# A change to a kernel

A Trainium2 kernel in Tile. Each change is traced through the code before it is run; then its result is given, and at the end why.

## The kernel

This version passes the check below.

~~~python
from contextlib import ExitStack, nullcontext
import concourse.bass as bass
import concourse.tile as tile
from concourse import mybir
from concourse.masks import make_identity
from concourse._compat import with_exitstack
F32 = mybir.dt.float32
F16 = mybir.dt.float16
BF = mybir.dt.bfloat16
I32 = mybir.dt.int32
U32 = mybir.dt.uint32
AF = mybir.ActivationFunctionType
ALU = mybir.AluOpType
AX = mybir.AxisListType
PSUM = bass.MemoryType.PSUM
P = 128
NCK = 8
LB = P * NCK
NE = 14
XS = 256.0
HS = 4096.0
WS = 4096.0
class Stream:
    def __init__(self, gen, n):
        self.gen, self.n, self.done, self.alive = gen, float(n), 0, True
    def step(self):
        try:
            next(self.gen)
            self.done += 1
        except StopIteration:
            self.alive = False
def merge(streams):
    streams = [s for s in streams if s is not None]
    while True:
        live = [s for s in streams if s.alive]
        if not live:
            return
        min(live, key=lambda s: s.done / s.n).step()
@with_exitstack
def mamba_moe_kernel(
    ctx: ExitStack,
    tc: tile.TileContext,
    x,
    in_w,
    conv_w,
    conv_b,
    norm_w,
    out_w,
    dt_bias,
    a_log,
    d_skip,
    router_w,
    rms_w,
    w1,
    w2,
    rms_ws,
    w1s,
    w2s,
    out,
    segs=None,
):
    nc = tc.nc
    NB = x.shape[0]
    if segs is None:
        segs = [NB // 2, NB - NB // 2]
    seg_lo = [sum(segs[:i]) for i in range(len(segs))]
    seg_of = [i for i, n in enumerate(segs) for _ in range(n)]
    xf = x.rearrange("b l d -> (b l) d")
    of = out.rearrange("b l d -> (b l) d")
    def pool(name, bufs, **kw):
        return ctx.enter_context(tc.tile_pool(name=name, bufs=bufs, **kw))
    cp = pool("const", 1)
    sp = pool("work", 2)
    pp = pool("ps", 1, space=PSUM)
    def psbig(name):
        return pp.tile([P, 2, 512], F32, tag="big", name=name, bufs=1)
    def psm(name):
        return pp.tile([P, 512], F32, tag="m", name=name, bufs=3)
    def mm(o, l, r, start=True, stop=True):
        return nc.tensor.matmul(o, lhsT=l, rhs=r, start=start, stop=stop)
    class Order:
        cur = None
        group = []
        prev = []
    def table(kind, bi):
        ins = bi.ins
        if Order.cur != kind:
            Order.prev, Order.group, Order.cur = Order.group, [], kind
        info = mybir.DependencyInfo(mybir.DependencyClass.NoSync, mybir.DependencyReason.DATA)
        deps = Order.prev if not Order.group else Order.group[:1]
        for d in deps:
            tc.add_manual_dep(ins, d.name, info, reason="activation table order")
        Order.group.append(ins)
        return bi
    def silu(o, i, scale=1.0):
        return table("S", nc.scalar.activation(o, i, AF.Silu, scale=scale))
    def exp(o, i, scale=1.0):
        return table("E", nc.scalar.activation(o, i, AF.Exp, scale=scale))
    ident = cp.tile([P, P], F32, name="ident")
    make_identity(nc, ident)
    cmask = sp.tile([P, P], F32, tag="cq", name="cmask", bufs=3)
    nc.gpsimd.memset(cmask, 1.0)
    nc.gpsimd.affine_select(out=cmask, in_=cmask, compare_op=ALU.is_ge, fill=0.0, base=0, pattern=[[1, P]], channel_multiplier=-1)
    tri_i = cp.tile([P, P], BF, name="tri_i")
    nc.vector.tensor_copy(tri_i, cmask)
    tri_s = cp.tile([P, P], BF, name="tri_s")
    nc.vector.tensor_tensor(tri_s, cmask, ident, ALU.subtract)
    ident_b = cp.tile([P, P], BF, name="ident_b")
    nc.vector.tensor_copy(ident_b, ident)
    negm = cp.tile([P, 4, P], BF, name="negm")
    nc.gpsimd.memset(negm, 0.0)
    nc.gpsimd.affine_select(out=negm, in_=negm, compare_op=ALU.is_ge, fill=-30000.0, base=0, pattern=[[0, 4], [1, P]], channel_multiplier=-1)
    ones = cp.tile([P, P], BF, name="ones")
    nc.vector.memset(ones, 1.0)
    def selector(name, shape, pattern, off):
        t = cp.tile(shape, BF, name=name)
        nc.gpsimd.memset(t, 0.0)
        for s in range(3):
            nc.gpsimd.affine_select(out=t, in_=t, compare_op=ALU.not_equal, fill=1.0, base=-off - 4 * s, pattern=pattern, channel_multiplier=1)
        return t
    NR = 36
    sel_i = selector("sel_i", [NR, 4, P], [[-1, 4], [0, P]], 0)
    sel_j = selector("sel_j", [NR, 4, P], [[-1, 4], [0, P]], 12)
    sel_e = selector("sel_e", [NR, 2, 2, 64], [[-2, 2], [-1, 2], [0, 64]], 24)
    wi_raw = sp.tile([P, 772], F32, tag="act", name="wi_raw", bufs=2)
    nc.sync.dma_start(wi_raw, in_w)
    wi_s = sp.tile([P, 772], F32, tag="act", name="wi_s", bufs=2)
    nc.scalar.activation(wi_s, wi_raw, AF.Copy, scale=WS)
    wi = cp.tile([P, 2, 772], F16, name="wi")
    nc.vector.tensor_copy(wi[:, 0, :], wi_s)
    nc.vector.tensor_tensor(wi[:, 1, :], wi_s, wi[:, 0, :], ALU.subtract)
    cw_raw = cp.tile([P, 4, 4], F32, name="cw_raw")
    for k in range(4):
        nc.scalar.dma_start(cw_raw[:, k, :], conv_w[k].rearrange("(c p) -> p c", p=P))
    cw = cp.tile([P, 4, 4], F32, name="cw")
    nc.vector.tensor_scalar_mul(cw, cw_raw, 1.0 / (XS * WS))
    cb = cp.tile([P, 4], F32, name="cb")
    nc.scalar.dma_start(cb, conv_b.rearrange("(c p) -> p c", p=P))
    dtb = cp.tile([P, 4], F32, name="dtb")
    nc.scalar.dma_start(dtb, dt_bias.partition_broadcast(P))
    alog = cp.tile([P, 4], F32, name="alog")
    nc.scalar.dma_start(alog, a_log.partition_broadcast(P))
    aneg = cp.tile([P, 4], F32, name="aneg")
    exp(aneg, alog)
    nc.vector.tensor_scalar_mul(aneg, aneg, -1.0)
    dvec = cp.tile([P, 2], F32, name="dvec")
    for h in range(4):
        nc.scalar.dma_start(dvec[(h % 2) * 64 : (h % 2) * 64 + 64, h // 2 : h // 2 + 1], d_skip[h : h + 1].partition_broadcast(64))
    nw = cp.tile([P, 2], F32, name="nw")
    nc.scalar.dma_start(nw, norm_w.rearrange("(c p) -> p c", p=P))
    wo = cp.tile([P, 2, P], F32, name="wo")
    nc.scalar.dma_start(wo, out_w.rearrange("(c p) m -> p c m", p=P))
    for q in range(2):
        nc.vector.tensor_scalar_mul(wo[:, q, :], wo[:, q, :], nw[:, q : q + 1])
    wr_s = cp.tile([P, NE], F32, name="wr_s")
    nc.scalar.dma_start(wr_s, router_w)
    nc.vector.tensor_scalar_mul(wr_s, wr_s, WS)
    wr = cp.tile([P, 2, NE], F16, name="wr")
    nc.vector.tensor_copy(wr[:, 0, :], wr_s)
    nc.vector.tensor_tensor(wr[:, 1, :], wr_s, wr[:, 0, :], ALU.subtract)
    rwr = cp.tile([P, NE + 2], F32, name="rwr")
    nc.scalar.dma_start(rwr[:, 0:NE], rms_w.rearrange("e d -> d e"))
    nc.scalar.dma_start(rwr[:, NE : NE + 2], rms_ws.rearrange("e d -> d e"))
    w1sh = cp.tile([P, 2, 2, 256], F16, name="w1sh")
    wdr = tc.dram_tile([NE * P, 512], F32, name="wdr")
    w2sh = cp.tile([P, 2, 2, P], F32, name="w2sh")
    nc.scalar.dma_start(w2sh, w2s.rearrange("e (k p) d -> p e k d", p=P))
    rw4 = cp.tile([P, NE + 2], F32, name="rw4")
    nc.vector.tensor_scalar_mul(rw4, rwr, WS)
    def split_w1(src, ie, hi, lo):
        t = sp.tile([P, 256], F32, tag="wp", name=f"wp{ie}", bufs=2)
        nc.sync.dma_start(t, src)
        nc.scalar.activation(t, t, AF.Copy, scale=rw4[:, ie : ie + 1])
        nc.scalar.copy(hi, t)
        nc.gpsimd.tensor_tensor(lo, t, hi, ALU.subtract)
    def prep_stream():
        for e in range(2):
            split_w1(w1s[e], NE + e, w1sh[:, e, 0, :], w1sh[:, e, 1, :])
            yield
        for e in range(NE):
            w = sp.tile([P, 512], F32, tag="wt", name=f"we{e}", bufs=8)
            wh = w[:, 0:256].bitcast(F16)
            split_w1(w1[e], e, wh[:, 0:256], wh[:, 256:512])
            nc.sync.dma_start(w[:, 256:512].rearrange("p (k d) -> p k d", d=P), w2[e].rearrange("(k p) d -> p k d", p=P))
            nc.sync.dma_start(wdr[e * P : (e + 1) * P, :], w)
            yield
    iota_i = cp.tile([P, NE], I32, name="iota_i")
    nc.gpsimd.iota(iota_i, pattern=[[1, NE]], base=0, channel_multiplier=0)
    iota_e = cp.tile([P, NE], F32, name="iota_e")
    nc.vector.tensor_copy(iota_e, iota_i)
    zrow = cp.tile([P, 256], F16, name="zrow")
    nc.gpsimd.memset(zrow, 0.0)
    slots = cp.tile([P, NB, 2, NCK], F32, name="slots")
    picks = cp.tile([P, NB, 2, NCK], F32, name="picks")
    gates = cp.tile([P, NB, 2, NCK], F32, name="gates")
    lall = cp.tile([P, 2, NCK, NE], F32, name="lall")
    mx8 = cp.tile([P, 2, NCK, 8], F32, name="mx8")
    magic = cp.tile([P, 16], I32, name="magic")
    nc.gpsimd.memset(magic, 0x5F3759DF)
    rtoks = [cp.tile([P, NCK, P], BF, name=f"rtok{i}") for i in range(1)]
    for r in rtoks:
        nc.gpsimd.memset(r, 0.0)
    xbufs, ybufs, caps, bases, ntls = [], [], [], [], []
    for i, n in enumerate(segs):
        ts_ = n * LB
        cap = ts_ + P
        nt = 2 * ts_ // P + NE
        nt += nt % 2
        nrow = NE * cap + (NE + 2) * P
        xb = tc.dram_tile([nrow, 256], F16, name=f"xbuf{i}")
        yb = tc.dram_tile([nt * P, P], F32, name=f"ybuf{i}")
        for k in range(NE + 2):
            z = nc.sync.dma_start(xb[NE * cap + k * P : NE * cap + (k + 1) * P, :], zrow)
            tc.add_to_no_dep_group(f"xb{i}", z.ins)
        xbufs.append(xb)
        ybufs.append(yb)
        caps.append(cap)
        ntls.append(nt)
        be = cp.tile([P, NE], F32, name=f"base{i}")
        nc.vector.tensor_scalar_mul(be, iota_e, float(cap))
        bases.append(be)
    resd = tc.dram_tile([NB * LB, P], F32, name="resd")
    def rsqrt(eng, y, a, n):
        t = sp.tile([P, 16], I32, tag="rsq_i", name="rsq_i", bufs=4)[:, 0:n]
        u = sp.tile([P, 16], F32, tag="rsq_u", name="rsq_u", bufs=4)[:, 0:n]
        nc.vector.tensor_scalar(t, a.bitcast(I32), 1, None, ALU.logical_shift_right)
        nc.vector.tensor_tensor(t, magic[:, 0:n], t, ALU.subtract)
        src = t.bitcast(F32)
        for k in range(3):
            eng.tensor_tensor(u, src, src, ALU.mult)
            eng.tensor_tensor(u, u, a, ALU.mult)
            eng.tensor_scalar(u, u, -0.5, 1.5, ALU.mult, ALU.add)
            eng.tensor_tensor(y, src, u, ALU.mult)
            src = y
    B = [dict() for _ in range(NB)]
    def st1a(b):
        d = B[b]
        xT = sp.tile([P, 2, 2, 4, P], F16, tag="xT", name=f"xT{b}", bufs=3)
        for h in range(2):
            xt = sp.tile([P, 512], F32, tag="cq", name=f"xt{b}_{h}", bufs=3)
            nc.sync.dma_start(
                xt.rearrange("p (c d) -> p c d", d=P), xf[b * LB + h * 512 : b * LB + (h + 1) * 512, :].rearrange("(c p) d -> p c d", p=P)
            )
            x16 = sp.tile([P, 2, 512], F16, tag="x16", name=f"x16_{b}_{h}", bufs=1)
            nc.scalar.activation(x16[:, 0, :], xt, AF.Copy, scale=XS)
            nc.vector.scalar_tensor_tensor(x16[:, 1, :], xt, XS, x16[:, 0, :], ALU.mult, ALU.subtract)
            nc.sync.dma_start_transpose(xT[:, h].rearrange("p s c d -> p (s c) d"), x16.rearrange("p s n -> p (s n)"))
            yield
        d["xT"] = xT
        yield
        pd = psm(f"pdt{b}")
        pdv = pd[:, 0:32].rearrange("p (c h) -> p c h", h=4)
        for c in range(NCK):
            for n, (i, j) in enumerate(((0, 0), (0, 1), (1, 0))):
                mm(pdv[:, c, :], xT[:, c // 4, i, c % 4, :], wi[:, j, 768:772], n == 0, n == 2)
        xd = sp.tile([P, NCK, 4], F32, tag="xd", name=f"xd{b}", bufs=2)
        nc.vector.scalar_tensor_tensor(xd, pdv, 1.0 / (XS * WS), dtb[:, None, :].to_broadcast([P, NCK, 4]), ALU.mult, ALU.add)
        d["xd"] = xd
        yield
    def soft(b):
        d = B[b]
        xd = d["xd"]
        shp = [P, NCK, 4]
        def t(n):
            return sp.tile(shp, F32, tag="sf_" + n, name=f"sf_{n}{b}", bufs=1)
        nab, u = t("nab"), t("u")
        nc.vector.scalar_tensor_tensor(nab, xd, -1.0, xd, ALU.mult, ALU.min)
        exp(u, nab)
        den, rec, s, s2, p = t("den"), t("rec"), t("s"), t("s2"), t("p")
        nc.vector.tensor_scalar_add(den, u, 2.0)
        nc.vector.reciprocal(rec, den)
        nc.vector.tensor_tensor(s, u, rec, ALU.mult)
        nc.vector.tensor_tensor(s2, s, s, ALU.mult)
        nc.vector.tensor_scalar_mul(p, s2, 1.0 / 15.0)
        for k in (13, 11, 9, 7, 5, 3):
            nc.vector.scalar_tensor_tensor(p, p, 1.0 / k, s2, ALU.add, ALU.mult)
        nc.vector.scalar_tensor_tensor(p, p, 1.0, s, ALU.add, ALU.mult)
        mpos = t("mpos")
        nc.vector.tensor_scalar_max(mpos, xd, 0.0)
        dt = sp.tile(shp, F32, tag="dt", name=f"dt{b}", bufs=2)
        nc.vector.scalar_tensor_tensor(dt, p, 2.0, mpos, ALU.mult, ALU.add)
        d["dt"] = dt
        a, r = t("a"), t("r")
        nc.vector.tensor_tensor(a, dt, aneg[:, None, :].to_broadcast(shp), ALU.mult)
        nc.vector.tensor_scalar_max(a, a, -104.0)
        a3 = sp.tile([P, 3, 32], BF, tag="a3", name=f"a3_{b}", bufs=2)
        af, rf = a.rearrange("p c h -> p (c h)"), r.rearrange("p c h -> p (c h)")
        nc.vector.tensor_copy(a3[:, 0, :], af)
        nc.vector.tensor_tensor(rf, af, a3[:, 0, :], ALU.subtract)
        nc.vector.tensor_copy(a3[:, 1, :], rf)
        nc.vector.tensor_tensor(a3[:, 2, :], rf, a3[:, 1, :], ALU.subtract)
        pc = psm(f"pcum{b}")
        for k, w in ((0, tri_i), (1, ones)):
            for n in range(3):
                mm(pc[:, k * 32 : k * 32 + 32], w, a3[:, n, :], n == 0, n == 2)
        cum, tot = (pc[:, k * 32 : k * 32 + 32].rearrange("p (c h) -> p c h", h=4) for k in range(2))
        k3 = sp.tile([P, 3, NCK, 4], F32, tag="k3", name=f"k3_{b}", bufs=1)
        nc.vector.tensor_copy(k3[:, 0], cum)
        nc.vector.tensor_scalar_mul(k3[:, 1], cum, -1.0)
        exp(k3[:, 2], cum)
        wd = t("wd")
        nc.vector.tensor_tensor(wd, tot, k3[:, 0], ALU.subtract)
        ew = sp.tile(shp, F32, tag="ew", name=f"ew{b}", bufs=2)
        exp(ew, wd)
        d["ew"] = ew
        et = sp.tile(shp, F32, tag="et", name=f"et{b}", bufs=2)
        exp(et, tot)
        d["et"] = et
        rt = rtoks[0]
        rv = rt[:, :, 0:NR].rearrange("p c (k s h) -> p s k c h", k=3, s=3)
        r3 = sp.tile([P, 3, NCK, 4], F32, tag="r3", name=f"r3_{b}", bufs=1)
        for k in range(3):
            nc.vector.tensor_copy(rv[:, 0, k], k3[:, k])
            nc.vector.tensor_tensor(r3[:, k], k3[:, k], rv[:, 0, k], ALU.subtract)
            nc.vector.tensor_copy(rv[:, 1, k], r3[:, k])
            nc.vector.tensor_tensor(rv[:, 2, k], r3[:, k], rv[:, 1, k], ALU.subtract)
        rT = sp.tile([P, NCK, P], BF, tag="rT", name=f"rT{b}", bufs=2)
        nc.sync.dma_start_transpose(rT, rt.rearrange("p c r -> p (c r)"))
        d["rT"] = rT
    def decay(b, c):
        d = B[b]
        rT = d["rT"]
        sg = pp.tile([P, 512], F32, tag="seg", name=f"seg{b}_{c}", bufs=1)
        mm(sg, ident_b, negm.rearrange("p h i -> p (h i)"), True, False)
        mm(sg, rT[0:NR, c, :], sel_j.rearrange("p h i -> p (h i)"), False, False)
        for h in range(4):
            mm(sg[:, h * P : (h + 1) * P], sel_i[:, h, :], rT[0:NR, c, :], False, h == 3)
        dm = sp.tile([P, 4, P], F32, tag="dm", name=f"dm{b}_{c}", bufs=8)
        exp(dm.rearrange("p h i -> p (h i)"), sg)
        d.setdefault("D", {})[c] = dm
    def gate_exp(b):
        t = sp.tile([P, NCK, NE], F32, tag="gl", name=f"gl{b}", bufs=1)
        nc.vector.tensor_tensor(t, lall[:, b % 2], mx8[:, b % 2, :, 0:1].to_broadcast([P, NCK, NE]), ALU.subtract)
        exp(t, t)
        z = sp.tile([P, NCK], F32, tag="gz", name=f"gz{b}", bufs=1)
        nc.vector.tensor_reduce(z, t, AX.X, ALU.add)
        e2 = sp.tile([P, NCK], F32, tag="ge", name=f"ge{b}", bufs=1)
        nc.vector.tensor_tensor(e2, mx8[:, b % 2, :, 1], mx8[:, b % 2, :, 0], ALU.subtract)
        exp(e2, e2)
        den = sp.tile([P, NCK], F32, tag="gd", name=f"gd{b}", bufs=1)
        nc.vector.scalar_tensor_tensor(den, z, 1e-9, e2, ALU.mult, ALU.add)
        nc.vector.tensor_scalar_add(den, den, 1.0)
        nc.vector.reciprocal(gates[:, b, 0, :], den)
        nc.vector.tensor_tensor(gates[:, b, 1, :], gates[:, b, 0, :], e2, ALU.mult)
    def proj(b, col):
        xT = B[b]["xT"]
        pb = psbig(f"pj{b}_{col}")
        for h in range(2):
            for n, (i, j) in enumerate(((0, 0), (0, 1), (1, 0))):
                mm(pb[:, h, :], wi[:, j, col : col + P], xT[:, h, i, :, :], n == 0, n == 2)
        return pb.rearrange("p a n -> p (a n)")
    def st1b(b):
        d = B[b]
        xx = [sp.tile([P, LB], F32, tag="xx", name=f"xx{b}_{q}", bufs=5) for q in range(2)]
        bc = [sp.tile([P, LB], F32, tag="bc", name=f"bc{b}_{q}", bufs=4) for q in range(2)]
        d["x"], d["bc"] = xx, bc
        for q, cv in enumerate(xx + bc):
            pb = proj(b, 256 + q * P)
            nc.scalar.activation(cv, pb, AF.Identity, bias=cb[:, q : q + 1], scale=cw[:, 0, q : q + 1])
            yield
            for k in range(1, 4):
                nc.vector.scalar_tensor_tensor(cv[:, k:], pb[:, : LB - k], cw[:, k, q : q + 1], cv[:, k:], ALU.mult, ALU.add)
            silu(cv, cv)
            yield
    def zgate(b, h):
        xT = B[b]["xT"]
        pb = psbig(f"pz{b}_{h}")
        for q in range(2):
            for n, (i, j) in enumerate(((0, 0), (0, 1), (1, 0))):
                mm(pb[:, q, :], wi[:, j, q * P : (q + 1) * P], xT[:, h, i, :, :], n == 0, n == 2)
        sz = sp.tile([P, 2, 512], F32, tag="sz", name=f"sz{b}_{h}", bufs=2)
        silu(sz.rearrange("p q n -> p (q n)"), pb.rearrange("p q n -> p (q n)"), scale=1.0 / (XS * WS))
        return sz
    def ssd(b):
        d = B[b]
        xx, bc, dt, ew, et, rT = d["x"], d["bc"], d["dt"], d["ew"], d["et"], d["rT"]
        eb = sp.tile([P, 2, LB], F32, tag="eb", name=f"eb{b}", bufs=1)
        for q in range(2):
            pb = psbig(f"peb{b}_{q}")
            for h in range(2):
                mm(pb[:, h, :], sel_e[:, q].rearrange("p a b -> p (a b)"), rT[0:NR, 4 * h : 4 * h + 4, :])
            nc.scalar.copy(eb[:, q, :], pb.rearrange("p a n -> p (a n)"))
            yield
        S = None
        for c in range(NCK):
            if c % 4 == 0:
                sz = zgate(b, c // 4)
                yield
            cs = slice(c * P, (c + 1) * P)
            tr = pp.tile([P, 4, P], F32, tag="tr", name=f"tr{b}_{c}", bufs=1)
            for q in range(2):
                nc.tensor.transpose(tr[:, q, :], xx[q][:, cs], ident)
            nc.tensor.transpose(tr[:, 2, :], bc[0][:, cs], ident)
            mm(tr[:, 3, :], bc[0][:, cs], bc[1][:, cs])
            xd = sp.tile([P, 256], F32, tag="xdt", name=f"xdt{b}_{c}", bufs=2)
            nc.vector.tensor_tensor(
                xd.rearrange("p (h k) -> p h k", h=4),
                tr[:, 0:2, :].rearrange("p q (a k) -> p (q a) k", a=2),
                dt[:, c, :, None].to_broadcast([P, 4, 64]),
                ALU.mult,
            )
            bt = sp.tile([P, P], F32, tag="bt", name=f"bt{b}_{c}", bufs=2)
            if c < NCK - 1:
                nc.scalar.copy(bt, tr[:, 2, :])
            m = sp.tile([P, 4, P], F32, tag="mm", name=f"mm{b}_{c}", bufs=2)
            nc.vector.tensor_tensor(m, d["D"][c], tr[:, 3:4, :].to_broadcast([P, 4, P]), ALU.mult)
            yield
            py = pp.tile([P, 4, P], F32, tag="y", name=f"py{b}_{c}", bufs=1)
            for h in range(4):
                mm(py[(h % 2) * 64 : (h % 2) * 64 + 64, h // 2, :], xd[:, h * 64 : (h + 1) * 64], m[:, h, :])
            if c == 0:
                nc.vector.tensor_copy(eb[:, :, cs], py[:, 0:2, :])
            else:
                for q in range(2):
                    mm(py[:, 2 + q, :], S[:, q * P : (q + 1) * P], bc[1][:, cs])
                nc.vector.tensor_tensor(eb[:, :, cs], py[:, 2:4, :], eb[:, :, cs], ALU.mult)
                nc.vector.tensor_tensor(eb[:, :, cs], py[:, 0:2, :], eb[:, :, cs], ALU.add)
            yield
            if c < NCK - 1:
                xs = sp.tile([P, 256], F32, tag="xs", name=f"xs{b}_{c}", bufs=2)
                nc.gpsimd.tensor_tensor(
                    xs.rearrange("p (h k) -> p h k", h=4),
                    xd.rearrange("p (h k) -> p h k", h=4),
                    ew[:, c, :, None].to_broadcast([P, 4, 64]),
                    ALU.mult,
                )
                pu = psm(f"pu{b}_{c}")
                mm(pu[:, 0:256], bt, xs)
                Sn = sp.tile([P, 256], F32, tag="S", name=f"S{b}_{c}", bufs=2)
                if c == 0:
                    nc.scalar.copy(Sn, pu[:, 0:256])
                else:
                    sd = sp.tile([P, 256], F32, tag="sd", name=f"sd{b}_{c}", bufs=2)
                    nc.vector.tensor_tensor(
                        sd.rearrange("p (h k) -> p h k", h=4),
                        S.rearrange("p (h k) -> p h k", h=4),
                        et[:, c, :, None].to_broadcast([P, 4, 64]),
                        ALU.mult,
                    )
                    nc.vector.tensor_tensor(Sn, pu[:, 0:256], sd, ALU.add)
                S = Sn
            yield
            if c % 4 == 3:
                hs = slice((c - 3) * P, (c + 1) * P)
                for q in range(2):
                    nc.vector.scalar_tensor_tensor(xx[q][:, hs], xx[q][:, hs], dvec[:, q : q + 1], eb[:, q, hs], ALU.mult, ALU.add)
                    nc.vector.tensor_tensor(xx[q][:, hs], xx[q][:, hs], sz[:, q, :], ALU.mult)
                yield
    def st3(b):
        d = B[b]
        g = d["x"]
        seg = seg_of[b]
        r = sp.tile([P, NCK, P], F32, tag="r", name=f"r{b}", bufs=1)
        nc.sync.dma_start(r, xf[b * LB : (b + 1) * LB, :].rearrange("(c p) d -> p c d", p=P))
        st = sp.tile([P, NCK, 6], F32, tag="bn", name=f"bn{b}", bufs=2)
        mv = sp.tile([P, NCK, 2], F32, tag="mv", name=f"mv{b}", bufs=2)
        ssq = sp.tile([P, NCK], F32, tag="ssq", name=f"ssq{b}", bufs=2)
        for c in range(NCK):
            cs = slice(c * P, (c + 1) * P)
            pg = psm(f"pg{b}_{c}")
            for q in range(2):
                nc.tensor.transpose(pg[:, q * P : (q + 1) * P], g[q][:, cs], ident)
            nc.scalar.activation(pg[:, 0:256], pg[:, 0:256], AF.Square, accum_out=ssq[:, c : c + 1])
            yield
        rs = sp.tile([P, NCK], F32, tag="rs", name=f"rs{b}", bufs=2)
        nc.vector.tensor_scalar(ssq, ssq, 1.0 / 256, 1e-5, ALU.mult, ALU.add)
        rsqrt(nc.gpsimd, rs, ssq, NCK)
        yield
        for h in range(2):
            po = psm(f"po{b}_{h}")
            for k in range(4):
                c = 4 * h + k
                cs = slice(c * P, (c + 1) * P)
                for q in range(2):
                    mm(po[:, k * P : (k + 1) * P], g[q][:, cs], wo[:, q, :], q == 0, q == 1)
            for k in range(4):
                c = 4 * h + k
                nc.vector.scalar_tensor_tensor(r[:, c, :], po[:, k * P : (k + 1) * P], rs[:, c : c + 1], r[:, c, :], ALU.mult, ALU.add)
                nc.vector.bn_stats(st[:, c, :], r[:, c, :])
                nc.vector.bn_aggr(mv[:, c, :], st[:, c, :])
                yield
        av = sp.tile([P, 2, NCK], F32, tag="av", name=f"av{b}", bufs=2)
        e2 = 1.1920929e-07
        nc.vector.tensor_scalar(av[:, 0, :], mv[:, :, 1], 1.0 + e2, e2 * 1e-5, ALU.mult, ALU.add)
        nc.vector.tensor_scalar_add(av[:, 1, :], mv[:, :, 1], 1e-5)
        ri = sp.tile([P, 2, NCK], F32, tag="ri", name=f"ri{b}", bufs=2)
        rsqrt(nc.gpsimd, ri.rearrange("p a c -> p (a c)"), av.rearrange("p a c -> p (a c)"), 2 * NCK)
        sc = sp.tile([P, 3, NCK], F32, tag="sc", name=f"sc{b}", bufs=2)
        nc.vector.tensor_scalar_mul(sc[:, 0, :], ri[:, 0, :], HS)
        nc.vector.scalar_tensor_tensor(sc[:, 1, :], mv[:, :, 0], -1.0, sc[:, 0, :], ALU.mult, ALU.mult)
        nc.vector.tensor_tensor(sc[:, 2, :], av[:, 0, :], ri[:, 0, :], ALU.mult)
        nc.vector.scalar_tensor_tensor(sc[:, 2, :], sc[:, 2, :], 1.0 / HS, ri[:, 1, :], ALU.mult, ALU.mult)
        yield
        hn16 = sp.tile([P, NCK, 2, P], F16, tag="hn16", name=f"hn16_{b}", bufs=1)
        hnT = sp.tile([P, NCK, 2, P], F16, tag="hnT", name=f"hnT{b}", bufs=1)
        for h in range(2):
            cs = slice(4 * h, 4 * h + 4)
            for c in range(4 * h, 4 * h + 4):
                nc.scalar.activation(r[:, c, :], r[:, c, :], AF.Identity, bias=sc[:, 1, c : c + 1], scale=sc[:, 0, c : c + 1])
            nc.scalar.copy(hn16[:, cs, 0, :], r[:, cs, :])
            nc.gpsimd.tensor_tensor(hn16[:, cs, 1, :], r[:, cs, :], hn16[:, cs, 0, :], ALU.subtract)
            nc.sync.dma_start_transpose(
                hnT[:, cs].rearrange("p c s d -> p (c s) d"), hn16[:, cs].rearrange("p c s d -> p (c s d)")
            )
            yield
        pl = psm(f"pl{b}")
        plv = pl[:, 0 : NCK * NE].rearrange("p (c e) -> p c e", e=NE)
        for c in range(NCK):
            for n, (i, j) in enumerate(((0, 0), (0, 1), (1, 0))):
                mm(plv[:, c, :], hnT[:, c, i, :], wr[:, j, :], n == 0, n == 2)
        lg = lall[:, b % 2]
        nc.vector.scalar_tensor_tensor(
            lg, plv, 1.0 / WS, sc[:, 2, :, None].to_broadcast([P, NCK, NE]), ALU.mult, ALU.mult
        )
        mi = sp.tile([P, NCK, 8], U32, tag="mi", name=f"mi{b}", bufs=2)
        for c in range(NCK):
            nc.vector.max(mx8[:, b % 2, c, :], lg[:, c, :])
            nc.vector.max_index(mi[:, c, :], mx8[:, b % 2, c, :], lg[:, c, :])
        yield
        mf = picks[:, b]
        nc.vector.tensor_copy(mf, mi[:, :, 0:2].rearrange("p c k -> p k c"))
        oh = sp.tile([P, 2, NCK, NE], BF, tag="oh", name=f"oh{b}", bufs=2)
        for k in range(2):
            nc.vector.tensor_tensor(
                oh[:, k],
                iota_e[:, None, :].to_broadcast([P, NCK, NE]),
                mf[:, k, :, None].to_broadcast([P, NCK, NE]),
                ALU.is_equal,
            )
        os_ = sp.tile([P, NCK, NE], BF, tag="os", name=f"os{b}", bufs=2)
        nc.vector.tensor_tensor(os_, oh[:, 0], oh[:, 1], ALU.add)
        pq = psm(f"pq{b}")
        n = NCK * NE
        osf = os_.rearrange("p c e -> p (c e)")
        mm(pq[:, 0:n], tri_s, osf, True, False)
        for k in range(1, NCK):
            mm(pq[:, k * NE : n], ones, osf[:, 0 : n - k * NE], False, k == NCK - 1)
        for c in range(NCK):
            mm(pq[:, n : n + NE], ones, os_[:, c, :], c == 0, c == NCK - 1)
        yield
        base = bases[seg]
        pe = sp.tile([P, NCK, NE], F32, tag="pe", name=f"pe{b}", bufs=2)
        nc.vector.tensor_tensor(
            pe, pq[:, 0:n].rearrange("p (c e) -> p c e", e=NE), base[:, None, :].to_broadcast([P, NCK, NE]), ALU.add
        )
        nc.vector.tensor_tensor(base, base, pq[:, n : n + NE], ALU.add)
        sl = sp.tile([P, 2, NCK, NE], F32, tag="sl", name=f"sl{b}", bufs=1)
        for k in range(2):
            nc.vector.tensor_tensor(sl[:, k], oh[:, k], pe, ALU.mult)
        nc.vector.tensor_reduce(slots[:, b], sl, AX.X, ALU.add)
        si = sp.tile([P, 2, NCK], I32, tag="si", name=f"si{b}", bufs=2)
        nc.vector.tensor_copy(si, slots[:, b])
        yield
        xb = xbufs[seg]
        def scatter(c):
            for k in range(2):
                sci = nc.gpsimd.indirect_dma_start(
                    out=xb,
                    out_offset=bass.IndirectOffsetOnAxis(ap=si[:, k, c : c + 1], axis=0),
                    in_=hn16[:, c].rearrange("p s d -> p (s d)"),
                    in_offset=None,
                )
                tc.declare_no_dep(sci.ins, group=f"xb{seg}", reason="disjoint rows")
                tc.add_to_no_dep_group(f"xb{seg}", sci.ins)
        for h in range(2):
            acts = []
            for e in range(2):
                pb = psbig(f"ps1_{b}_{h}_{e}")
                for k in range(2):
                    for n_, (i, j) in enumerate(((0, 0), (0, 1), (1, 0))):
                        mm(pb[:, k, :], w1sh[:, e, j, k * P : (k + 1) * P], hnT[:, 4 * h : 4 * h + 4, i, :], n_ == 0, n_ == 2)
                a = sp.tile([P, 2, 512], F32, tag="act", name=f"act{b}_{h}_{e}", bufs=2)
                silu(a.rearrange("p k n -> p (k n)"), pb.rearrange("p k n -> p (k n)"), scale=1.0 / (HS * WS))
                acts.append(a)
                scatter(4 * h + 2 * e)
                yield
            ps = psm(f"ps2_{b}_{h}")
            for c in range(4):
                for e in range(2):
                    for k in range(2):
                        mm(ps[:, c * P : (c + 1) * P], acts[e][:, k, c * P : (c + 1) * P], w2sh[:, e, k, :], e + k == 0, e + k == 2)
                if c % 2 == 1:
                    scatter(4 * h + c)
                yield
            for c in range(4):
                cc = 4 * h + c
                nc.vector.scalar_tensor_tensor(r[:, cc, :], r[:, cc, :], sc[:, 2, cc : cc + 1], ps[:, c * P : (c + 1) * P], ALU.mult, ALU.add)
            nc.sync.dma_start(
                resd[b * LB + h * 512 : b * LB + (h + 1) * 512, :].rearrange("(c p) d -> p c d", p=P), r[:, 4 * h : 4 * h + 4, :]
            )
            yield
    def seg_table(i):
        cap, nt, xb = caps[i], ntls[i], xbufs[i]
        bi = sp.tile([1, NE], I32, tag="tb_bi", name=f"tb_bi{i}", bufs=1)
        nc.vector.tensor_copy(bi, bases[i][0:1, :])
        for e in range(NE):
            rv = nc.sync.value_load(bi[0:1, e : e + 1], min_val=e * cap, max_val=(e + 1) * cap - P)
            z = nc.sync.dma_start(xb[bass.ds(rv, P), :], zrow)
            tc.declare_no_dep(z.ins, group=f"xb{i}", reason="disjoint rows")
            tc.add_to_no_dep_group(f"xb{i}", z.ins)
        cnt = sp.tile([P, NE], F32, tag="tb_cnt", name=f"tb_cnt{i}", bufs=1)
        nc.vector.scalar_tensor_tensor(cnt, iota_e, -float(cap), bases[i], ALU.mult, ALU.add)
        ci = sp.tile([P, NE], I32, tag="tb_ci", name=f"tb_ci{i}", bufs=1)
        nc.vector.tensor_scalar_add(ci, cnt, 127.0)
        nc.vector.tensor_scalar(ci, ci, 7, None, ALU.logical_shift_right)
        ntp = sp.tile([P, NE], F32, tag="tb_ntf", name=f"tb_ntf{i}", bufs=1)
        nc.vector.tensor_copy(ntp, ci)
        one = sp.tile([P, NE], F32, tag="tb_one", name=f"tb_one{i}", bufs=1)
        nc.vector.memset(one, 1.0)
        tcp = sp.tile([P, NE], F32, tag="tb_tcum", name=f"tb_tcum{i}", bufs=1)
        nc.vector.tensor_tensor_scan(tcp, one, ntp, 0.0, ALU.mult, ALU.add)
        delta = sp.tile([P, NE], F32, tag="tb_delta", name=f"tb_delta{i}", bufs=1)
        nc.vector.tensor_tensor(delta, tcp, ntp, ALU.subtract)
        nc.vector.tensor_scalar_mul(delta, delta, float(P))
        nc.vector.scalar_tensor_tensor(delta, iota_e, -float(cap), delta, ALU.mult, ALU.add)
        ntf, tcum = ntp[0:1, :], tcp[0:1, :]
        ki = sp.tile([1, nt], I32, tag="tb_ki", name=f"tb_ki{i}", bufs=1)
        nc.gpsimd.iota(ki, pattern=[[1, nt]], base=0, channel_multiplier=0)
        kf = sp.tile([1, nt], F32, tag="tb_kf", name=f"tb_kf{i}", bufs=1)
        nc.vector.tensor_copy(kf, ki)
        cmp = sp.tile([1, nt, NE], F32, tag="cmp", name=f"cmp{i}", bufs=1)
        bshape = [1, nt, NE]
        nc.vector.tensor_tensor(cmp, tcum[:, None, :].to_broadcast(bshape), kf[:, :, None].to_broadcast(bshape), ALU.is_le)
        ek = sp.tile([1, nt], F32, tag="tb_ek", name=f"tb_ek{i}", bufs=1)
        nc.vector.tensor_reduce(ek, cmp, AX.X, ALU.add)
        nc.vector.tensor_tensor(cmp, cmp, ntf[:, None, :].to_broadcast(bshape), ALU.mult)
        sk = sp.tile([1, nt], F32, tag="tb_sk", name=f"tb_sk{i}", bufs=1)
        nc.vector.tensor_reduce(sk, cmp, AX.X, ALU.add)
        nc.vector.tensor_tensor(sk, kf, sk, ALU.subtract)
        nc.vector.tensor_scalar_mul(sk, sk, float(P))
        nc.vector.scalar_tensor_tensor(sk, ek, float(cap), sk, ALU.mult, ALU.add)
        trow = sp.tile([1, nt], I32, tag="tb_trow", name=f"tb_trow{i}", bufs=1)
        nc.vector.tensor_copy(trow, sk)
        texp = sp.tile([1, nt], I32, tag="tb_texp", name=f"tb_texp{i}", bufs=1)
        nc.vector.tensor_scalar(ek, ek, float(NE - 1), float(P), ALU.min, ALU.mult)
        nc.vector.tensor_copy(texp, ek)
        return trow, texp, delta
    def tiles(i, tab):
        trow, texp, _ = tab
        cap, nt, xb, yb = caps[i], ntls[i], xbufs[i], ybufs[i]
        rmax = NE * cap + (NE + 1) * P
        last = []
        for t in range(0, nt, 2):
            p1 = psm(f"p1_{i}_{t}")
            ws = []
            for k in range(2):
                with tc.issue_after(last[-6].ins) if len(last) >= 6 else nullcontext():
                    rv = nc.sync.value_load(trow[0:1, t + k : t + k + 1], min_val=0, max_val=rmax)
                    ev = nc.sync.value_load(texp[0:1, t + k : t + k + 1], min_val=0, max_val=(NE - 1) * P)
                w = sp.tile([P, 512], F32, tag="wt", name=f"wt{i}_{t}_{k}", bufs=8)
                nc.sync.dma_start(w, wdr[bass.ds(ev, P), :])
                hT = sp.tile([P, 2, P], F16, tag="hT", name=f"hT{i}_{t}_{k}", bufs=8)
                last.append(nc.sync.dma_start_transpose(hT, xb[bass.ds(rv, P), :]))
                ws.append(w)
                wh = w[:, 0:256].bitcast(F16)
                for h in range(2):
                    for n, (a, j) in enumerate(((0, 0), (0, 1), (1, 0))):
                        mm(p1[:, (2 * k + h) * P : (2 * k + h + 1) * P], wh[:, j * 256 + h * P : j * 256 + (h + 1) * P], hT[:, a, :], n == 0, n == 2)
            a = sp.tile([P, 4, P], F32, tag="ract", name=f"ra{i}_{t}", bufs=3)
            silu(a.rearrange("p k n -> p (k n)"), p1, scale=1.0 / (HS * WS))
            yield
            p2 = psm(f"p2_{i}_{t}")
            for k in range(2):
                w2t = ws[k][:, 256:512]
                for h in range(2):
                    mm(p2[:, k * P : (k + 1) * P], a[:, 2 * k + h, :], w2t[:, h * P : (h + 1) * P], h == 0, h == 1)
            y = sp.tile([P, 2, P], F32, tag="yt", name=f"yt{i}_{t}", bufs=4)
            nc.scalar.copy(y.rearrange("p k d -> p (k d)"), p2[:, 0:256])
            nc.sync.dma_start(yb[t * P : (t + 2) * P, :].rearrange("(k p) d -> p k d", p=P), y)
            yield
    def comb(b, delta):
        seg = seg_of[b]
        yb = ybufs[seg]
        st = sp.tile([P, NCK, 6], F32, tag="bn", name=f"cbn{b}", bufs=2)
        mv = sp.tile([P, NCK, 2], F32, tag="mv", name=f"cmv{b}", bufs=2)
        bshape = [P, 2 * NCK, NE]
        oh = sp.tile(bshape, F32, tag="sl", name=f"coh{b}", bufs=1)
        nc.vector.tensor_tensor(
            oh,
            iota_e[:, None, :].to_broadcast(bshape),
            picks[:, b].rearrange("p k c -> p (k c)")[:, :, None].to_broadcast(bshape),
            ALU.is_equal,
        )
        nc.vector.tensor_tensor(oh, oh, delta[:, None, :].to_broadcast(bshape), ALU.mult)
        df = sp.tile([P, 2 * NCK], F32, tag="df", name=f"df{b}", bufs=1)
        nc.vector.tensor_reduce(df, oh, AX.X, ALU.add)
        si = sp.tile([P, 2, NCK], I32, tag="csi", name=f"csi{b}", bufs=2)
        nc.vector.tensor_tensor(si.rearrange("p k c -> p (k c)"), df, slots[:, b].rearrange("p k c -> p (k c)"), ALU.add)
        for h in range(2):
            q = sp.tile([P, 4, P], F32, tag="cq", name=f"cq{b}_{h}", bufs=3)
            tok = slice(b * LB + h * 512, b * LB + (h + 1) * 512)
            nc.sync.dma_start(q, resd[tok, :].rearrange("(c p) d -> p c d", p=P))
            for k in range(4):
                c = 4 * h + k
                for j in range(2):
                    yg = sp.tile([P, P], F32, tag=f"yg{j}", name=f"yg{b}_{c}_{j}", bufs=3)
                    nc.gpsimd.indirect_dma_start(
                        out=yg, out_offset=None, in_=yb, in_offset=bass.IndirectOffsetOnAxis(ap=si[:, j, c : c + 1], axis=0)
                    )
                    nc.vector.scalar_tensor_tensor(q[:, k, :], yg, gates[:, b, j, c : c + 1], q[:, k, :], ALU.mult, ALU.add)
                nc.vector.bn_stats(st[:, c, :], q[:, k, :])
                nc.vector.bn_aggr(mv[:, c, :], st[:, c, :])
                yield
            hs = slice(4 * h, 4 * h + 4)
            sc = sp.tile([P, 3, 4], F32, tag="csc", name=f"csc{b}_{h}", bufs=2)
            nc.vector.tensor_scalar_add(sc[:, 0, :], mv[:, hs, 1], 1e-5)
            rsqrt(nc.gpsimd, sc[:, 1, :], sc[:, 0, :], 4)
            nc.vector.scalar_tensor_tensor(sc[:, 2, :], mv[:, hs, 0], -1.0, sc[:, 1, :], ALU.mult, ALU.mult)
            for k in range(4):
                nc.scalar.activation(q[:, k, :], q[:, k, :], AF.Identity, bias=sc[:, 2, k : k + 1], scale=sc[:, 1, k : k + 1])
            nc.sync.dma_start(of[tok, :].rearrange("(c p) d -> p c d", p=P), q)
            yield
    def combs(i, delta):
        for b in range(seg_lo[i], seg_lo[i] + segs[i]):
            yield from comb(b, delta)
    def S_(f, b, n):
        return Stream(f(b), n) if 0 <= b < NB else None
    pend = []
    for s in range(-2, NB + 2):
        if 0 <= s + 1 < NB:
            soft(s + 1)
        if 0 <= s < NB:
            for c in range(NCK):
                decay(s, c)
        if 0 <= s - 2 < NB:
            gate_exp(s - 2)
        streams = [S_(ssd, s, 36), S_(st1b, s + 1, 11), S_(st1a, s + 2, 5), S_(st3, s - 1, 46)]
        if s == -2:
            streams.append(Stream(prep_stream(), NE + 2))
        for i in range(len(segs)):
            if s == seg_lo[i] + segs[i] + 1:
                tab = seg_table(i)
                def run(i=i, tab=tab):
                    yield from tiles(i, tab)
                    yield from combs(i, tab[2])
                streams.append(Stream(run(), ntls[i] + 10 * segs[i]))
        merge(streams)
_INS = [
    "L0_attn_x",
    "L0_attn_in_proj_w",
    "L0_attn_conv_w",
    "L0_attn_conv_b",
    "L0_attn_norm_w",
    "L0_attn_out_proj_w",
    "L0_attn_dt_bias",
    "L0_attn_A_log",
    "L0_attn_D",
    "L0_ffn_router_w",
    "L0_ffn_rms_w",
    "L0_ffn_w1",
    "L0_ffn_w2",
    "L0_ffn_rms_w_s",
    "L0_ffn_w1_s",
    "L0_ffn_w2_s",
]
def kernel(**inputs):
    import numpy as np
    import concourse.bacc as bacc
    from concourse.bass_utils import run_bass_kernel_spmd
    nc = bacc.Bacc("TRN2", target_bir_lowering=False, num_devices=1)
    arrays, args = {}, []
    for name in _INS:
        a = np.ascontiguousarray(inputs[name])
        arrays[f"in_{name}_dram"] = a
        args.append(nc.dram_tensor(f"in_{name}_dram", a.shape, mybir.dt.from_np(a.dtype), kind="ExternalInput").ap())
    shape = inputs["L0_attn_x"].shape
    args.append(nc.dram_tensor("out_0_dram", shape, F32, kind="ExternalOutput").ap())
    with tile.TileContext(nc) as tc:
        mamba_moe_kernel(tc, *args)
    r = run_bass_kernel_spmd(nc, [arrays], core_ids=[0])
    return r.results[0]["out_0_dram"]
~~~

## The check

Each version is built for the chip and then run in the instruction-level simulator with its race detector on. The run must end, and the outputs must be finite and agree with the reference within bounds. A version can fail by a data race, a semaphore race, a deadlock, NaN or inf, wrong values, a read of memory that it has not written, or a refusal by the build. The simulator fills memory that was never written with NaN and refuses most reads of bytes that still belong to an earlier tile. Tile gives a tile its slot at its first write; tiles of one tag take their slots in the order in which the code first writes them, while other ready work may be reordered; a deadlock over slots is found when the kernel is built.

## Change 1, to the kernel above

~~~diff
--- before.py
+++ after.py
@@ -640,34 +640,63 @@
         cap, nt, xb, yb = caps[i], ntls[i], xbufs[i], ybufs[i]
         rmax = NE * cap + (NE + 1) * P
         last = []
-        for t in range(0, nt, 2):
-            p1 = psm(f"p1_{i}_{t}")
+        G = 4
+        def regs(t):
+            n8 = min(2 * G, nt - t)
+            with tc.issue_after(last[-2].ins) if len(last) >= 2 else nullcontext():
+                return tuple(
+                    nc.values_load_multi_w_load_instructions(
+                        tb[0:1, t : t + n8],
+                        engines=[mybir.EngineType.SP],
+                        min_val=0,
+                        max_val=mx,
+                        skip_runtime_bounds_check_because="the table is built on chip and clamped to this range",
+                    )[1]
+                    for tb, mx in ((trow, rmax), (texp, (NE - 1) * P))
+                )
+        for t0 in range(0, nt, G):
+            g = min(G, nt - t0)
+            if t0 % (2 * G) == 0:
+                rvs, evs = regs(t0)
+            xg = sp.tile([P, G, 2, P], F16, tag="xg", name=f"xg{i}_{t0}", bufs=2)
+            hT = sp.tile([P, G, 2, P], F16, tag="hT", name=f"hT{i}_{t0}", bufs=3)
             ws = []
-            for k in range(2):
-                with tc.issue_after(last[-6].ins) if len(last) >= 6 else nullcontext():
-                    rv = nc.sync.value_load(trow[0:1, t + k : t + k + 1], min_val=0, max_val=rmax)
-                    ev = nc.sync.value_load(texp[0:1, t + k : t + k + 1], min_val=0, max_val=(NE - 1) * P)
-                w = sp.tile([P, 512], F32, tag="wt", name=f"wt{i}_{t}_{k}", bufs=8)
-                nc.sync.dma_start(w, wdr[bass.ds(ev, P), :])
-                hT = sp.tile([P, 2, P], F16, tag="hT", name=f"hT{i}_{t}_{k}", bufs=8)
-                last.append(nc.sync.dma_start_transpose(hT, xb[bass.ds(rv, P), :]))
+            for k in range(g):
+                nc.sync.dma_start(xg[:, k].rearrange("p s d -> p (s d)"), xb[bass.ds(rvs[(t0 + k) % (2 * G)], P), :])
+            tr_ = nc.sync.dma_start_transpose(
+                hT[:, 0:g].rearrange("p k s d -> p (k s) d"), xg[:, 0:g].rearrange("p k s d -> p (k s d)")
+            )
+            last.append(tr_)
+            for k in range(g):
+                w = sp.tile([P, 512], F32, tag="wt", name=f"wt{i}_{t0}_{k}", bufs=8)
+                nc.sync.dma_start(w, wdr[bass.ds(evs[(t0 + k) % (2 * G)], P), :])
                 ws.append(w)
-                wh = w[:, 0:256].bitcast(F16)
-                for h in range(2):
-                    for n, (a, j) in enumerate(((0, 0), (0, 1), (1, 0))):
-                        mm(p1[:, (2 * k + h) * P : (2 * k + h + 1) * P], wh[:, j * 256 + h * P : j * 256 + (h + 1) * P], hT[:, a, :], n == 0, n == 2)
-            a = sp.tile([P, 4, P], F32, tag="ract", name=f"ra{i}_{t}", bufs=3)
-            silu(a.rearrange("p k n -> p (k n)"), p1, scale=1.0 / (HS * WS))
-            yield
-            p2 = psm(f"p2_{i}_{t}")
-            for k in range(2):
-                w2t = ws[k][:, 256:512]
-                for h in range(2):
-                    mm(p2[:, k * P : (k + 1) * P], a[:, 2 * k + h, :], w2t[:, h * P : (h + 1) * P], h == 0, h == 1)
-            y = sp.tile([P, 2, P], F32, tag="yt", name=f"yt{i}_{t}", bufs=4)
-            nc.scalar.copy(y.rearrange("p k d -> p (k d)"), p2[:, 0:256])
-            nc.sync.dma_start(yb[t * P : (t + 2) * P, :].rearrange("(k p) d -> p k d", p=P), y)
-            yield
+            for t in range(0, g, 2):
+                p1 = psm(f"p1_{i}_{t0}_{t}")
+                for k in range(2):
+                    wh = ws[t + k][:, 0:256].bitcast(F16)
+                    for h in range(2):
+                        for n, (a, j) in enumerate(((0, 0), (0, 1), (1, 0))):
+                            mm(
+                                p1[:, (2 * k + h) * P : (2 * k + h + 1) * P],
+                                wh[:, j * 256 + h * P : j * 256 + (h + 1) * P],
+                                hT[:, t + k, a, :],
+                                n == 0,
+                                n == 2,
+                            )
+                a = sp.tile([P, 4, P], F32, tag="ract", name=f"ra{i}_{t0}_{t}", bufs=3)
+                silu(a.rearrange("p k n -> p (k n)"), p1, scale=1.0 / (HS * WS))
+                yield
+                p2 = psm(f"p2_{i}_{t0}_{t}")
+                for k in range(2):
+                    w2t = ws[t + k][:, 256:512]
+                    for h in range(2):
+                        mm(p2[:, k * P : (k + 1) * P], a[:, 2 * k + h, :], w2t[:, h * P : (h + 1) * P], h == 0, h == 1)
+                y = sp.tile([P, 2, P], F32, tag="yt", name=f"yt{i}_{t0}_{t}", bufs=4)
+                nc.scalar.copy(y.rearrange("p k d -> p (k d)"), p2[:, 0:256])
+                tt = t0 + t
+                nc.sync.dma_start(yb[tt * P : (tt + 2) * P, :].rearrange("(k p) d -> p k d", p=P), y)
+                yield
     def comb(b, delta):
         seg = seg_of[b]
         yb = ybufs[seg]
@@ -715,8 +744,16 @@
             yield from comb(b, delta)
     def S_(f, b, n):
         return Stream(f(b), n) if 0 <= b < NB else None
-    pend = []
-    for s in range(-2, NB + 2):
+    plan = []
+    for i, n in enumerate(segs):
+        first = seg_lo[i] + n + 1
+        span = min(n, NB + 2 - first) if i < len(segs) - 1 else 1
+        plan.append((first, max(span, 1)))
+    back = []
+    class Part:
+        def __init__(self, st, n):
+            self.st, self.left = st, n
+    for s in range(-2, NB + 3):
         if 0 <= s + 1 < NB:
             soft(s + 1)
         if 0 <= s < NB:
@@ -727,14 +764,38 @@
         streams = [S_(ssd, s, 36), S_(st1b, s + 1, 11), S_(st1a, s + 2, 5), S_(st3, s - 1, 46)]
         if s == -2:
             streams.append(Stream(prep_stream(), NE + 2))
-        for i in range(len(segs)):
-            if s == seg_lo[i] + segs[i] + 1:
+        for i, (first, span) in enumerate(plan):
+            if s == first:
                 tab = seg_table(i)
-                def run(i=i, tab=tab):
-                    yield from tiles(i, tab)
-                    yield from combs(i, tab[2])
-                streams.append(Stream(run(), ntls[i] + 10 * segs[i]))
-        merge(streams)
+                back.append(Part(tiles(i, tab), (span, ntls[i] + 1)))
+                back.append(Part(combs(i, tab[2]), (span, 10 * segs[i] + 1)))
+                back[-1].after = back[-2]
+        quota = []
+        for pt in list(back):
+            if getattr(pt, "after", None) is not None and pt.after in back:
+                if s < NB + 1:
+                    continue
+            k, left = pt.left
+            n = -(-left // k) if s < NB + 1 else left
+            quota.append((pt, n))
+            pt.left = (max(k - 1, 1), left - n)
+            if pt.left[1] <= 0:
+                back.remove(pt)
+        def run(pt, n):
+            for _ in range(n):
+                try:
+                    next(pt.st)
+                except StopIteration:
+                    return
+                yield
+        if s < NB + 1:
+            streams += [Stream(run(pt, n), n) for pt, n in quota]
+            merge(streams)
+        else:
+            merge(streams)
+            for pt, n in quota:
+                for _ in run(pt, n):
+                    pass
 _INS = [
     "L0_attn_x",
     "L0_attn_in_proj_w",
~~~

### Trace

1. Hunks in order.
 - Hunk 1, `tiles`. Tiles go in groups of `G = 4`. `regs` loads up to eight row values and eight expert values on SP. The new tag `xg` has two slots of `[P,4,2,P]` F16, 2048 bytes each. `hT` changes from eight slots of 512 bytes to three of 2048 bytes. The transpose source moves from `xb` in DRAM to `xg` in SBUF. Tags `wt`, `m`, `ract` and `yt` keep their depths.
 - Hunk 2, before the main loop. `plan`, `back` and `Part` appear, and the loop gains a trip, `range(-2, NB + 3)`.
 - Hunk 3. The single generator `run`, with `yield from tiles` followed by `yield from combs`, becomes two `Part` objects whose work is shared out over several trips through `quota`.

2. Group arithmetic. `nt = 2 * ts_ // P + NE` is 16n + 14 for a segment of n batches, which is even, 2 modulo 4 and 6 modulo 8. For n = 4, nt = 78.
 - First trip: t0 = 0, n8 = 8, g = 4, indices 0..3.
 - Second trip: t0 = 4, indices 4..7 of the same load.
 - Last two trips: t0 = 72 has n8 = min(8, 6) = 6 and indices 0..3; t0 = 76 has g = 2 and indices 4 and 5.
 Every index lies inside the loaded list. The values are snapped per call and used before the next `regs`, so the group size is sound.

3. Is the transposed layout the one that the matmuls read? `xg` is filled with `xg[:, k].rearrange("p s d -> p (s d)")` from 128 rows of 256 halves. Reading it as `p (k s d)` and writing `p (k s) d` gives one 128 by 128 block per (k, s). That is the form used for `hn16` into `hnT`. `hT[:, t + k, a, :]` then holds part a of tile t + k. For g = 2 only `0:2` is written and only `0:2` is read. The dtype is two bytes, the destination is SBUF and the issuer is SP, as the Trainium skill's DMA page asks.

4. Slots of `hT`, `xg` and `wt`. One group holds one `xg`, one `hT` and four `wt` slots. The next group's four `wt` tiles fit in eight, and `hT` has three slots. Each group's release depends only on its own matmuls and on its transpose. No circular wait appears inside `tiles`.

5. Space. Before: 8 × 512 = 4096 bytes. After: 3 × 2048 + 2 × 2048 = 10240 bytes, a growth of 6144 bytes per partition. Adding the printed tags with NB = 8 (nt = 78) gives roughly 186.5 thousand bytes for `work` and about 20 thousand for `const`. That is near 206.5 thousand of the about 208 KiB that the Trainium skill's SBUF page leaves usable. The shape of `x` is not printed, and `cmp`, the table rows, `slots`, `picks` and `gates` grow with NB. So the fit holds at 8 and remains open for a larger NB.

6. Step counts. In `tiles` each pair yields twice, so there are nt yields, and `ntls[i] + 1` calls of `next` finish it. `comb` yields (4 + 1) × 2 = 10 per batch, and `10 * segs[i] + 1` finishes `combs`. No work is lost.

7. When does each part run? Segment 0 with n0 batches has first = n0 + 1 and span = min(n0, NB + 1 - n0) = n0. Take NB = 8, n0 = 4: first = 5, span = 4, tiles left = 79, combs left = 41. Quotas are computed in list order, tiles before combs.
 - s = 5: tiles n = ceil(79/4) = 20, left (3, 59). Combs: `pt.after in back` is true, so `continue`.
 - s = 6: n = 20, left (2, 39). Combs skip.
 - s = 7: n = 20, left (1, 19). Combs skip.
 - s = 8: n = 19, left (1, 0). Here `if pt.left[1] <= 0:` leads to `back.remove(pt)` inside the same `for pt in list(back)` pass, before any of those 19 steps has been taken.
 The loop then reaches the combs part in that pass.

8. Is combs held back at s = 8? The test is `pt.after in back`, and tiles has just been removed, so it is false and there is no `continue`. Combs receives k = 4, n = ceil(41/4) = 11. Since s = 8 < NB + 1 = 9, the code executes `streams += [Stream(run(pt, n), n) for pt, n in quota]` and `merge(streams)`. The two parts are separate streams in one merge, and nothing makes combs wait for tiles.

9. What order does the merge emit? `min(live, key=lambda s: s.done / s.n)` starts with every ratio at 0. st3(7) takes one step, then tiles its 61st, then combs its first. At that moment 60 yields lie behind tiles, so 30 pairs are stored, rows of tiles 0..59; the 61st step emits only matmuls and a silu.
 The first combs step emits `nc.gpsimd.indirect_dma_start(out=yg, ..., in_=yb, ...)` for c = 0, that is 128 tokens by two picks.

10. Do those picks touch rows not yet stored? Segment 0 has 4096 tokens and 8192 picks, at least 64 tiles, and with partial tiles about 71. The `texp`/`trow` tables lay experts out in ascending order. Tiles 60 and above therefore hold the last experts, and 256 picks almost surely include one of them.
 The store `nc.sync.dma_start(yb[tt * P : ...], y)` for those rows is traced after the gather.

11. Could the dependency tracking repair the order? Dependencies follow traced order. The gather precedes the store, so the later store waits for the gather, which is write after read. The gather is ordered, only to the wrong side, so no race is reported. `ybuf0` has no initial fill: `zrow` goes only into `xb`. Its unwritten rows hold NaN in the simulator.

12. Where does that NaN go? `nc.vector.scalar_tensor_tensor(q[:, k, :], yg, gates[...], q[:, k, :], ALU.mult, ALU.add)` multiplies NaN by a gate and adds it, so `q` becomes NaN. `bn_stats`, the normalisation and the store into `of` carry it to the output.

13. Does another NB escape? The last tiles trip is s = n0 + span = 2·n0, which is NB or NB - 1, always below NB + 1. For n0 = 1 all tiles and the first combs run in one merge, with still less of `yb` stored. The last segment, at s = NB + 1, takes the `else` branch and runs tiles to the end before combs, which is sound. The extra trip s = NB + 2 finds `back` empty.

14. `gates` on the new trips: combs for segment 0 at s = NB reads batches whose `gate_exp(s - 2)` ran earlier, and the last batch's runs at NB + 1 before its combs. That holds.

15. Weighing. The certain fault is the early removal from `back`: segment 0's combine gathers `yb` rows before they are stored, on every schedule. It is a read of unwritten DRAM, forecast to appear as NaN in `yg`, `q` and the output. A report as an unwritten read is the near alternative, and a space refusal is possible only with a large NB.

Verdict before the run: it produces NaN or inf (chance of passing: 4 in 100).

### Result

The version produced NaN or inf.

~~~text
NonfiniteError: ybuf0_185 has 2304 nan elements, 14.0625% of the runs that the gather moves
~~~

## Trying a fix

Step 8 found it. The gather from `ybuf0` moves 128 rows of 128 values, 16384; 2304 is 14.0625% of that, the amount of 18 whole rows not yet stored. `pt.after in back` must test the list as it stood when the trip began.

~~~diff
--- before.py
+++ after.py
@@ -772,6 +772,7 @@
                 back[-1].after = back[-2]
         quota = []
-        for pt in list(back):
-            if getattr(pt, "after", None) is not None and pt.after in back:
+        held = list(back)
+        for pt in held:
+            if getattr(pt, "after", None) is not None and pt.after in held:
                 if s < NB + 1:
                     continue
~~~

Removing tiles no longer frees combs in the same trip, so every `yb` store is traced before the first gather. For NB = 8 all of segment 0's combine moves to s = 9, after `seg_table(1)`. Its reads of the first `tb_delta` tile then hold up the second tile's write, but need nothing from it; the failing build already had such reads. No space is added. A slot deadlock or hidden fault remains the small risk. Chance of passing: 85 in 100.

The patched version passed the check.

The pass bears out the order cure for the tested shape; the patched version was not run on a chip. The patch cures the fault and gives up the overlap of segment 0's first combine steps with its last `tiles` trip, and with `st3(7)` at the assumed NB = 8. The forecast's "every `yb` store is traced before the first gather" holds within one segment only: segment 0's gathers come before the stores into `ybuf1`. The pass shows no slot deadlock over `tb_delta`.

## Why change 1 failed

The rule is Tile's: its dependencies follow traced order, so a read is ordered after a write only if the write is traced first. A store traced later waits for the gather, and no line fills `yb` beforehand. The original kernel was protected by `yield from tiles(i, tab)` followed by `yield from combs(i, tab[2])`. A chip would be harmed: the gather would fetch old HBM bytes into the result (not run).

The trace in hindsight. The forecast of NaN was right. Steps 7 and 8 decided it, and they hold. The quotas 20, 20, 20, 19 and 11 recount correctly for the assumed NB = 8.

Step 9 is false in "emits only matmuls and a silu": with 60 yields done, the 61st step opens the group t0 = 60, so it also emits four loads of `xg`, a transpose and four weight loads. The 60 stored tiles stand.

Steps 5, 7, 8, 9 and 10 rested on NB = 8, which is not printed; about 71 tiles in step 10 is an estimate. The result settles step 5's space doubt for the tested shape, since the build reached a run. It also settles the form of the report in step 15: the check named NaN at the gather, before the path of step 12.

To carry over. When a change splits sequential generators into parts scheduled by a list, check whether the "predecessor finished" test reads a list edited when work is assigned rather than when it has been emitted; Tile orders a read after a write only if the write is traced first.
